# A change to a kernel

A Trainium2 kernel in Tile for eight cores. Each change is traced through the code before it is run; then its result is given, and at the end why.

## The inputs

From the reference program:

~~~python
kernel_name = 'mk_xattn_ffn_d1_seqx_r4_c04711'
~~~

The reference program's inputs, by name, type and shape, before any split over the cores:

~~~text
x: bfloat16 [4, 512, 256]
ctx_1024: bfloat16 [4, 512, 256]
L0_xattn_Wq: bfloat16 [256, 256]
L0_xattn_bq: bfloat16 [256]
L0_xattn_Wk: bfloat16 [256, 256]
L0_xattn_bk: bfloat16 [256]
L0_xattn_Wv: bfloat16 [256, 256]
L0_xattn_bv: bfloat16 [256]
L0_xattn_Wo: bfloat16 [256, 256]
L0_xattn_bo: bfloat16 [256]
L0_ffn_w1: bfloat16 [1024, 256]
L0_ffn_b1: bfloat16 [1024]
L0_ffn_w2: bfloat16 [256, 1024]
L0_ffn_b2: bfloat16 [256]
~~~

## The kernel

This version passes the check below.

~~~python
import numpy as np
import concourse.bass as bass
import concourse.tile as tile
from concourse import mybir
from concourse.libnrt import (
    PhysicalAddress,
    get_dma_mask_from_physical,
    logical_to_physical_core_id,
)
from concourse.kernels.custom_comms.operand import DstId, remote_transfer
BF = mybir.dt.bfloat16
FP16 = mybir.dt.float16
F32 = mybir.dt.float32
ALU = mybir.AluOpType
ACT = mybir.ActivationFunctionType
AX = mybir.AxisListType
ENG = mybir.EngineType
ALL8 = ("core_a", "core_b", "hbm")
L = 512
MAGIC = 1536.0
def input_shard_spec():
    batch = (("core_a", "core_b"), None, None)
    return {
        "x": batch,
        "ctx_1024": batch,
        "L0_xattn_Wq": ("hbm", None),
        "L0_xattn_bq": ("hbm",),
        "L0_xattn_Wk": ("hbm", None),
        "L0_xattn_bk": ("hbm",),
        "L0_xattn_Wv": ("hbm", None),
        "L0_xattn_bv": ("hbm",),
        "L0_ffn_w1": (ALL8, None),
        "L0_ffn_w2": (None, ALL8),
    }
def _tables():
    p = np.arange(128)
    m = np.arange(128)
    fwd = np.zeros((128, 2, 2, 2, 128))
    for tt in range(2):
        t = (2 * p + tt)[:, None]
        for par in range(2):
            ang = 2 * np.pi * (((2 * m + par)[None, :] * t) % L) / L
            fwd[:, tt, par, 0] = np.cos(ang)
            fwd[:, tt, par, 1] = np.sin(ang)
        fwd[:, tt, 0, 1, 0] = (-1.0) ** t[:, 0]
    fwd /= 16.0
    inv = np.zeros((128, 2, 3, 256))
    tau = np.arange(256)[None, :]
    for par in range(2):
        ang = 2 * np.pi * (((2 * m + par)[:, None] * tau) % L) / L
        inv[:, 0, par] = 2 * np.cos(ang)
        inv[:, 1, par] = 2 * np.sin(ang)
    inv[0, 0, 0] = 1.0
    inv[0, 1, 0] = (-1.0) ** tau[0]
    inv[:, :, 2] = -inv[:, :, 1]
    ident = np.eye(128)
    head = (p[:, None] // 16 == np.arange(8)[None, :]).astype(float)
    ind = np.zeros((128, 4, 32))
    ind[:, 0] = np.concatenate([head, head, head, head], 1)
    ind[:, 1] = np.concatenate([head, -head, head, -head], 1)
    ind[:, 2:4] = -ind[:, 0:2]
    dm = np.zeros((128, 16))
    for h in range(8):
        dm[h, h] = dm[8 + h, h] = 0.5
        dm[h, 8 + h] = 0.5
        dm[8 + h, 8 + h] = -0.5
    row = np.zeros((128, 128))
    row[0, 0] = L / 16.0
    f16 = np.float16
    sel = np.zeros((128, 128))
    for h in range(8):
        sel[h, h::8] = 1.0
    e0 = np.zeros((128, 128))
    e0[0] = 1.0
    cst = np.concatenate([ident, np.zeros((128, 128)), ind.reshape(128, 128), dm, row, sel, e0], 1).astype(f16)
    cst[:, 128:256] = (np.eye(128).astype(np.uint16) * 0x3F80).view(f16)
    return fwd.reshape(128, 1024).astype(f16), inv.reshape(128, 1536).astype(f16), cst
def kernel(tc, ins, outs):
    nc = tc.nc
    with (
        tc.sbuf_pool(name="sb", bufs=1) as sb,
        tc.psum_pool(name="psA", bufs=2) as psA,
        tc.psum_pool(name="psB", bufs=3) as psB,
        tc.psum_pool(name="psC", bufs=2) as psC,
        tc.psum_pool(name="psF", bufs=1) as psF,
        tc.manual_schedule(engines={ENG.PE, ENG.DVE, ENG.Activation, ENG.Pool}),
    ):
        _body(tc, nc, ins, outs, sb, psA, psB, psC, psF)
def _body(tc, nc, ins, outs, sb, psA, psB, psC, psF):
    out = outs[0]
    fwd_np, inv_np, cst_np = _tables()
    fwd_d = nc.inline_tensor(fwd_np, name="dft_fwd")
    inv_d = nc.inline_tensor(inv_np, name="dft_inv")
    cst_d = nc.inline_tensor(cst_np, name="consts")
    NC = cst_np.shape[1]
    x_d, ctx_d = ins["x"], ins["ctx_1024"]
    V, S, G, T = nc.vector, nc.scalar, nc.gpsimd, nc.tensor
    def row(ap):
        return ap.unsqueeze(0)
    def t(shape, dt, name):
        return sb.tile(shape, dt, name=name)
    def pa(shape, dt, name):
        return psA.tile(shape, dt, name=name, tag="A")
    def pb(shape, dt, name):
        return psB.tile(shape, dt, name=name, tag="B")
    def pcc(shape, dt, name):
        return psC.tile(shape, dt, name=name, tag="C")
    x_sb = t([128, 4, 256], BF, "x_sb")
    c_sb = t([128, 4, 256], BF, "c_sb")
    fwd = t([128, 2, 2, 2, 128], FP16, "fwd")
    inv = t([128, 2, 3, 256], FP16, "inv")
    cst = t([128, NC], FP16, "cst")
    wkq = t([128, 2, 256], BF, "wkq")
    wv = t([128, 256], BF, "wv")
    wo = t([128, 2, 256], BF, "wo")
    w12 = t([128, 2, 256], BF, "w12")
    bqk = t([128, 3, 128], BF, "bqk")
    b2 = t([128, 256], BF, "b2")
    bo = t([128, 256], BF, "bo")
    b1 = t([128, 1024], BF, "b1")
    xo = t([128, 2, 256], BF, "xo")
    def half(ap, h):
        return ap[0, h * 256 : (h + 1) * 256, :].rearrange("(p t) d -> p (t d)", t=2)
    def hv(tl, h):
        return tl[:, 2 * h : 2 * h + 2, :].rearrange("p t d -> p (t d)")
    dma = nc.sync.dma_start
    dma(hv(x_sb, 0), half(x_d, 0))
    dma(hv(x_sb, 1), half(x_d, 1))
    dma(
        c_sb[:].rearrange("p (h t) d -> p h (t d)", h=2),
        ctx_d[0, :, :].rearrange("(h p t) d -> p h (t d)", h=2, t=2),
    )
    dma(fwd[:].rearrange("p a b c d -> p (a b c d)"), fwd_d[:, :])
    dma(cst[:], cst_d[:, :])
    dma(w12[:, 0], ins["L0_ffn_w1"][:, :])
    dma(w12[:, 1].rearrange("p (t f) -> p t f", t=2), ins["L0_ffn_w2"][:, :].rearrange("(t p) f -> p t f", p=128))
    dma(wkq[:, 0], ins["L0_xattn_Wk"][:, :])
    dma(wkq[:, 1], ins["L0_xattn_Wq"][:, :])
    dma(wv[:], ins["L0_xattn_Wv"][:, :].rearrange("(h k) d -> k h d", k=16))
    dma(wo[:], ins["L0_xattn_Wo"][:, :].rearrange("(t p) c -> p t c", p=128))
    dma(bqk[:, 1, :], row(ins["L0_xattn_bk"][:]).broadcast_to([128, 128]))
    dma(bqk[:, 0, :], row(ins["L0_xattn_bq"][:]).broadcast_to([128, 128]))
    dma(bqk[:, 2, :], row(ins["L0_xattn_bv"][:]).broadcast_to([128, 128]))
    dma(inv[:].rearrange("p a b c -> p (a b c)"), inv_d[:, :])
    pid = nc.sync.partition_id()
    dma(xo[:], x_d[0, bass.ds((pid % 2) * 256, 256), :].rearrange("(t p) d -> p t d", p=128))
    dma(bo[:], row(ins["L0_xattn_bo"][:]).broadcast_to([128, 256]))
    dma(b2[:], row(ins["L0_ffn_b2"][:]).broadcast_to([128, 256]))
    dma(b1[:], row(ins["L0_ffn_b1"][:]).broadcast_to([128, 1024]))
    id16 = cst[:, 0:128]
    ident = cst[:, 128:256].bitcast(BF)
    ind = cst[:, 256:384].rearrange("p (a b) -> p a b", a=4)
    dmask = cst[0:16, 384:400]
    dc0 = cst[:, 400:528]
    sel = cst[0:16, 528:656]
    ones0 = cst[:, 656:784]
    zf = t([128, 512], BF, "zf")
    V.memset(zf[:], 0.0)
    eps = t([128, 1], F32, "eps")
    V.memset(eps[:], 1e-5)
    warm = t([128, 1], F32, "warm")
    S.preload_act_table_set("natural_log_exp_and_others")
    ones_f = t([128, 128], F32, "ones_f")
    G.memset(ones_f[:], 1.0 / (1024 * 256))
    mcol = t([128, 1], BF, "mcol")
    G.memset(mcol[:], -1.0 / 256)
    self_ = t([16, 128], F32, "self")
    mhalf = t([128, 1], F32, "mhalf")
    G.memset(mhalf[:], -0.5)
    pf = psF.tile([128, 512], F32, name="pf")
    def fill(n, cols=512):
        for _ in range(n):
            T.matmul(pf[:, 0:cols], lhsT=zf[:, 0:128], rhs=zf[:, 0:cols], start=True, stop=True)
    absall = t([128, 8, 2], F32, "absall")
    wall = t([128, 8, 512], BF, "wall")
    oall = t([128, 2, 256], FP16, "oall")
    yall = t([128, 2, 8, 256], BF, "yall")
    cm = tc.collective(
        replica_groups=[list(range(8))],
        shared_outs=[absall[:], wall[:], oall[:], yall[:]],
        sems=6,
    )
    cc = cm.__enter__()
    s_abs, s_w, s_pair, s_y0, s_ya, s_yb = cc.sems
    st = t([128, 4, 6], F32, "st")
    mv = t([128, 4, 2], F32, "mv")
    lnv = t([128, 4], F32, "lnv")
    rstd = t([128, 4], F32, "rstd")
    V.bn_stats(st[:, 0, :], x_sb[:, 0, :])
    V.bn_stats(st[:, 1, :], x_sb[:, 1, :])
    V.bn_aggr(mv[:, 0, :], st[:, 0, :])
    V.bn_aggr(mv[:, 1, :], st[:, 1, :])
    V.bn_stats(st[:, 2, :], x_sb[:, 2, :])
    V.bn_stats(st[:, 3, :], x_sb[:, 3, :])
    V.bn_aggr(mv[:, 2, :], st[:, 2, :])
    V.bn_aggr(mv[:, 3, :], st[:, 3, :])
    for hh in range(2):
        r = slice(2 * hh, 2 * hh + 2)
        S.activation(lnv[:, r], mv[:, r, 1], ACT.Ln, bias=eps[:])
        S.activation(rstd[:, r], lnv[:, r], ACT.Exp, scale=-0.5)
    ce = t([128, 2, 256], FP16, "ce")
    cd = t([128, 2, 256], FP16, "cd")
    G.tensor_tensor(ce[:], c_sb[:, 0:2, :], c_sb[:, 2:4, :], ALU.add)
    G.tensor_tensor(cd[:], c_sb[:, 0:2, :], c_sb[:, 2:4, :], ALU.subtract)
    xn = t([128, 4, 256], FP16, "xn")
    for i in range(4):
        V.tensor_scalar(xn[:, i, :], x_sb[:, i, :], mv[:, i, 0:1], rstd[:, i : i + 1], ALU.subtract, ALU.mult)
    xe = t([128, 2, 256], FP16, "xe")
    xd = t([128, 2, 256], FP16, "xd")
    V.tensor_tensor(xe[:], xn[:, 0:2, :], xn[:, 2:4, :], ALU.add)
    V.tensor_tensor(xd[:], xn[:, 0:2, :], xn[:, 2:4, :], ALU.subtract)
    part = t([128, 2], F32, "part")
    junk = t([128, 256], BF, "junk")
    S.activation(junk[:], w12[:, 0], ACT.Abs, accum_out=part[:, 0:1])
    S.activation(junk[:], w12[:, 1], ACT.Abs, accum_out=part[:, 1:2])
    inc = cc.remote_dma_broadcast_einops(absall[:], part[:], remote_sem=s_abs, repeat="R p f -> S p R f")
    def dft_part(pp, par, src):
        for dt_ in range(2):
            for tt in range(2):
                T.matmul(
                    pp[dt_][:, :, par, :],
                    lhsT=src[:, tt, dt_ * 128 : (dt_ + 1) * 128],
                    rhs=fwd[:, tt, par, :, :],
                    start=tt == 0,
                    stop=tt == 1,
                )
    wT = t([128, 3, 2, 128], BF, "wT")
    fill(10)
    cfp = [pb([128, 2, 2, 128], F32, f"cf_ps{d}") for d in range(2)]
    xfp = [pcc([128, 2, 2, 128], F32, f"xf_ps{d}") for d in range(2)]
    dft_part(cfp, 0, ce)
    ps = pa([128, 2, 2, 128], BF, "ps_wT")
    for k in range(2):
        for d in range(2):
            T.transpose(ps[:, k, d, :], wkq[:, k, d * 128 : (d + 1) * 128], ident)
    S.copy(wT[:, 0:2], ps[:])
    dft_part(cfp, 1, cd)
    dft_part(xfp, 0, xe)
    dft_part(xfp, 1, xd)
    psv = pa([128, 2, 128], BF, "ps_wv")
    for d in range(2):
        T.transpose(psv[:, d, :], wv[:, d * 128 : (d + 1) * 128], ident)
    cf = t([128, 2, 2, 2, 128], FP16, "cf")
    S.copy(cf[:, 0], cfp[0][:])
    V.tensor_copy(cf[:, 1], cfp[1][:])
    cc.wait_inc(s_abs, inc, acquire=[absall[:]])
    xf = t([128, 2, 2, 2, 128], FP16, "xf")
    S.copy(xf[:, 0], xfp[0][:])
    S.copy(wT[:, 2], psv[:])
    tot = t([128, 2], F32, "tot")
    V.tensor_reduce(tot[:], absall[:].rearrange("p r k -> p k r"), AX.X, ALU.add)
    V.tensor_copy(xf[:, 1], xfp[1][:])
    def proj(f, k, cs, p):
        for dt_ in range(2):
            T.matmul(
                p[:],
                lhsT=wT[:, k, dt_, :],
                rhs=f[:, dt_, cs],
                start=dt_ == 0,
                stop=dt_ == 1,
            )
            if dt_ == 0 and cs == 0:
                T.matmul(
                    p[:, 0, 0:1],
                    lhsT=bqk[:, 1 - k, :],
                    rhs=dc0[:, 0:1],
                    start=False,
                    stop=False,
                    skip_group_check=True,
                )
    wop = t([128, 2, 256], BF, "wop")
    for j in range(2):
        for ct in range(2):
            G.tensor_copy(
                wop[:, j, ct * 128 : (ct + 1) * 128].rearrange("p (k h) -> p k h", h=8),
                wo[:, j, ct * 128 : (ct + 1) * 128].rearrange("p (h k) -> p k h", k=16),
            )
    K = t([128, 2, 2, 128], FP16, "K")
    KX = t([128, 2, 128], FP16, "KX")
    kf = [pb([128, 2, 128], F32, f"kf{cs}") for cs in range(2)]
    proj(cf, 0, 1, kf[1])
    proj(cf, 0, 0, kf[0])
    S.copy(K[:, 1], kf[1][:])
    S.copy(K[:, 0], kf[0][:])
    pm = pa([128, 2], F32, "pm")
    T.matmul(pm[:], lhsT=ones_f[:], rhs=tot[:], start=True, stop=True)
    def flat(ap):
        return ap.rearrange("p a b -> p (a b)")
    G.tensor_copy(KX[:, 0, 0:1], K[:, 1, 0, 0:1])
    G.memset(K[:, 1, 0, 0:1], 0.0)
    G.tensor_copy(flat(KX[:])[:, 1:256], flat(K[:, 0])[:, 1:256])
    qf = [pcc([128, 2, 128], F32, f"qf{cs}") for cs in range(2)]
    proj(xf, 1, 0, qf[0])
    proj(xf, 1, 1, qf[1])
    mw = t([128, 4], F32, "mw")
    V.tensor_scalar(mw[:, 0:2], pm[:], 1e-5, None, ALU.max)
    thr = t([128, 4], F32, "thr")
    V.tensor_scalar(thr[:, 0:2], mw[:, 0:2], 0.5, None, ALU.mult)
    V.tensor_scalar(thr[:, 2:4], mw[:, 0:2], -0.5, None, ALU.mult)
    qs = t([128, 2, 2, 128], FP16, "qs")
    P1 = t([128, 2, 2, 128], FP16, "P1")
    P2 = t([128, 2, 2, 128], FP16, "P2")
    V.tensor_tensor(P1[:, 0], qf[0][:], K[:, 0], ALU.mult)
    S.copy(qs[:, 1], qf[1][:])
    S.copy(qs[:, 0], qf[0][:])
    V.tensor_tensor(P1[:, 1], qs[:, 1], K[:, 1], ALU.mult)
    V.tensor_tensor(P2[:, 1], qs[:, 1], KX[:], ALU.mult)
    V.tensor_tensor(P2[:, 0], qs[:, 0], K[:, 1], ALU.mult)
    vf = [pb([128, 2, 128], F32, f"vf{cs}") for cs in range(2)]
    for cs in range(2):
        for par in range(2):
            dc = cs == 0 and par == 0
            for dt_ in range(2):
                T.matmul(
                    vf[cs][:, par, :],
                    lhsT=cf[:, dt_, cs, par, :],
                    rhs=wT[:, 2, dt_, :],
                    start=dt_ == 0,
                    stop=dt_ == 1 and not dc,
                )
            if dc:
                T.matmul(
                    vf[cs][:, par, :],
                    lhsT=dc0,
                    rhs=bqk[:, 2, :].rearrange("p (h k) -> p k h", k=16),
                    start=False,
                    stop=True,
                )
    Vv = t([128, 2, 2, 128], FP16, "Vv")
    VX = t([128, 2, 128], FP16, "VX")
    S.copy(Vv[:, 0], vf[0][:])
    S.copy(Vv[:, 1], vf[1][:])
    xb = t([128, 2, 256], F32, "xb")
    G.tensor_tensor(xb[:], xo[:], bo[:].unsqueeze(1).broadcast_to([128, 2, 256]), ALU.add)
    xm = t([128, 2], F32, "xm")
    xc0 = t([128, 2, 256], FP16, "xc0")
    for i in range(2):
        S.activation(junk[:], xb[:, i], ACT.Copy, scale=-1.0 / 256, accum_out=xm[:, i : i + 1])
    for i in range(2):
        S.activation(xc0[:, i], xb[:, i], ACT.Identity, bias=xm[:, i : i + 1])
    G.tensor_copy(VX[:], Vv[:, 0])
    G.tensor_copy(VX[0:1, 0, :], Vv[0:1, 1, 0, :])
    G.memset(Vv[0:1, 1, 0, :], 0.0)
    pP = pa([128, 2, 2, 32], F32, "pP")
    for cs, P in ((0, P1), (1, P2)):
        for par in range(2):
            for j in range(2) if cs == 0 else (1, 0):
                T.matmul(
                    pP[:, cs, par, :],
                    lhsT=P[:, j, par, :],
                    rhs=ind[:, par + (2 if cs and j == 0 else 0), :],
                    start=j == cs,
                    stop=j == 1 - cs,
                )
    Psb = t([128, 2, 2, 32], FP16, "Psb")
    SC = 256.0 / (L * 16)
    gt = t([128, 2, 256], BF, "gt")
    lt = t([128, 2, 256], BF, "lt")
    qw = t([128, 2, 256], BF, "qw")
    def compare(k):
        V.tensor_scalar(lt[:, k], w12[:, k], thr[:, 2 + k : 3 + k], None, ALU.is_lt)
        V.tensor_scalar(gt[:, k], w12[:, k], thr[:, k : k + 1], None, ALU.is_gt)
    compare(0)
    fill(1)
    V.tensor_scalar(Psb[:], pP[:], SC, None, ALU.mult)
    compare(1)
    V.tensor_tensor(qw[:].rearrange("p a b -> p (a b)"), gt[:].rearrange("p a b -> p (a b)"), lt[:].rearrange("p a b -> p (a b)"), ALU.subtract)
    corr = pa([32, 256], F32, "corr")
    order = [(0, 0), (0, 1), (1, 0), (1, 1)]
    for n, (cs, par) in enumerate(order):
        T.matmul(corr[:], lhsT=Psb[:, cs, par, :], rhs=inv[:, cs, par, :], start=n == 0, stop=n == 3)
    pw = pa([128, 4, 128], BF, "pw12")
    for k in range(4):
        T.transpose(pw[:, k, :], qw[:, k // 2, (k % 2) * 128 : (k % 2) * 128 + 128], ident)
    qwT = t([128, 512], BF, "qwT")
    S.copy(qwT[:], pw[:].rearrange("p a b -> p (a b)"))
    inc = cc.remote_dma_broadcast_einops(wall[:], qwT[:], remote_sem=s_w, repeat="R p f -> S p R f")
    pwo = pcc([128, 2, 256], BF, "pwo")
    pwm = pcc([128, 2], F32, "pwm")
    for ct in range(2):
        for j in range(2):
            T.transpose(pwo[:, ct, j * 128 : (j + 1) * 128], wop[:, j, ct * 128 : (ct + 1) * 128], ident)
    for ct in range(2):
        for j in range(2):
            T.matmul(pwm[:, ct : ct + 1], lhsT=wop[:, j, ct * 128 : (ct + 1) * 128], rhs=mcol[:], start=j == 0, stop=j == 1)
    fill(3)
    V.tensor_copy(self_[:], sel)
    v16 = t([32, 16], F32, "v16")
    v8 = t([32, 8], F32, "v8")
    V.max(v16[:, 0:8], corr[:])
    swap = [(i ^ 8) for i in range(32)]
    V.stream_shuffle(v16[:, 8:16], v16[:, 0:8], swap)
    nb = t([32, 1], F32, "nb")
    V.tensor_reduce(nb[:], v16[:], AX.X, ALU.max, negate=True)
    V.max(v8[:], v16[:])
    Ex = t([16, 256], FP16, "Ex")
    S.activation(Ex[:], corr[0:16, :], ACT.Exp, bias=nb[0:16, :])
    E6 = t([16, 6], F32, "E6")
    ssum = t([16, 1], F32, "ssum")
    S.activation(E6[:], v8[0:16, 0:6], ACT.Exp, bias=nb[0:16, :], accum_out=ssum[:])
    W = t([16, 256], FP16, "W")
    V.scalar_tensor_tensor(W[:], corr[0:16, :], v8[0:16, 5:6], Ex[:], ALU.is_ge, ALU.mult)
    woT = t([128, 2, 256], BF, "woT")
    woC = t([128, 2, 256], FP16, "woC")
    wom = t([128, 2], F32, "wom")
    S.copy(wom[:], pwm[:])
    S.copy(woT[:], pwo[:])
    for ct in range(2):
        S.activation(woC[:, ct], pwo[:, ct], ACT.Identity, bias=wom[:, ct : ct + 1])
    pW = pa([128, 2, 16], F32, "pW")
    for tt in range(2):
        T.matmul(pW[:, tt, :], lhsT=W[:].rearrange("h (p t) -> h t p", t=2)[:, tt, :], rhs=dmask, start=True, stop=True)
    WT = t([128, 2, 16], FP16, "WT")
    V.tensor_copy(WT[:], pW[:])
    pF = pa([128, 2, 2, 8], F32, "pF")
    for cs in range(2):
        for par in range(2):
            for tt in range(2):
                T.matmul(
                    pF[:, cs, par, :],
                    lhsT=fwd[:, tt, par, cs, :],
                    rhs=WT[:, tt, par * 8 : par * 8 + 8],
                    start=tt == 0,
                    stop=tt == 1,
                )
    prs = pa([128, 1], F32, "prs")
    T.matmul(prs[:], lhsT=self_[:], rhs=ssum[:], start=True, stop=True)
    fill(2)
    Fs = t([128, 2, 2, 8], FP16, "Fs")
    V.tensor_copy(Fs[:], pF[:])
    PA = t([128, 2, 2, 128], FP16, "PA")
    PB = t([128, 2, 2, 128], FP16, "PB")
    RI = t([128, 2, 2, 128], FP16, "RI")
    def hk(ap):
        return ap.rearrange("p a (k h) -> p a k h", h=8)
    def bc(cs):
        return Fs[:, cs].unsqueeze(2).broadcast_to([128, 2, 16, 8])
    V.tensor_tensor(hk(PA[:, 0]), hk(Vv[:, 0]), bc(0), ALU.mult)
    V.tensor_tensor(hk(PB[:, 0]), hk(Vv[:, 1]), bc(1), ALU.mult)
    G.tensor_tensor(hk(PB[:, 1]), hk(VX[:]), bc(1), ALU.mult)
    V.tensor_tensor(hk(PA[:, 1]), hk(Vv[:, 1]), bc(0), ALU.mult)
    V.tensor_tensor(RI[:, 0], PA[:, 0], PB[:, 0], ALU.subtract)
    rc = t([128, 1], F32, "rc")
    V.reciprocal(rc[:], prs[:])
    V.tensor_tensor(RI[:, 1], PA[:, 1], PB[:, 1], ALU.add)
    osb = t([128, 2, 256], FP16, "osb")
    po = [pcc([128, 256], F32, f"po{hf}") for hf in range(2)]
    for cs in range(2):
        for hf in range(2):
            for par in range(2):
                T.matmul(
                    po[hf][:],
                    lhsT=RI[:, cs, par, :],
                    rhs=inv[:, cs, par + (hf if par else 0), :],
                    start=cs + par == 0,
                    stop=cs + par == 2,
                )
    S.activation(osb[:, 0], po[0][:], ACT.Copy, scale=rc[:])
    V.tensor_scalar(osb[:, 1], po[1][:], rc[:], None, ALU.mult)
    S.preload_act_table_set("gelu_and_others")
    for arm in tc.SwitchCoreId([ENG.Pool], n=128):
        me = arm.logical % 8
        node = arm.node_id_4 & 1
        transfers = []
        taken = 0
        for hf in (0, 1):
            pd = logical_to_physical_core_id(arm.logical - me % 2 + hf, node, trn_type="TRN2")
            to = PhysicalAddress.from_phys(pd)
            free = get_dma_mask_from_physical(arm.pa.phys, pd) & ~taken
            eng = [e for e in range(16) if free >> e & 1][:8]
            mask = sum(1 << e for e in eng)
            taken |= mask
            assert len(eng) == 8
            transfers.append(
                remote_transfer(
                    dst_ids=[DstId(rid=to.rid, pnc=to.pnc)],
                    dma_engine_mask=mask,
                    remote_sem=s_pair.sem,
                    src=osb[:, hf],
                    dst=oall[:, me % 2],
                )
            )
        cc.remote_dma_fused(transfers)
    cc.wait_inc(s_pair, 16, acquire=[oall[:]])
    cc.wait_inc(s_w, inc, acquire=[wall[:]])
    xc = [pcc([128, 256], F32, f"xc{i}") for i in range(2)]
    xs = [pb([128, 256], F32, f"xs{i}") for i in range(2)]
    xr = pb([128, 2, 256], F32, "xr")
    def head(p, i):
        T.matmul(p[:], lhsT=id16, rhs=xc0[:, i, :], start=True, stop=False)
    def heads(p, i):
        for s in range(2):
            T.matmul(p[:], lhsT=oall[:, s, i * 128 : (i + 1) * 128], rhs=woC[:, s, :], start=False, stop=s == 1)
    for i in range(2):
        head(xs[i], i)
        head(xc[i], i)
    fill(6)
    for i in range(2):
        heads(xs[i], i)
        heads(xc[i], i)
    for i in range(2):
        T.matmul(xr[:, i], lhsT=ones0, rhs=bo[:], start=True, stop=False)
        T.matmul(xr[:, i], lhsT=ones0, rhs=b2[:], start=False, stop=False)
        T.matmul(xr[:, i], lhsT=ident, rhs=xo[:, i, :], start=False, stop=False)
        for s in range(2):
            T.matmul(xr[:, i], lhsT=oall[:, s, i * 128 : (i + 1) * 128], rhs=woT[:, s, :], start=False, stop=s == 1)
    fill(2)
    xqT = t([128, 2, 2, 128], BF, "xqT")
    x1b = t([128, 2, 256], F32, "x1b")
    xsq = t([128, 256], BF, "xsq")
    mx = [t([128, 8], F32, f"mx_{i}") for i in range(2)]
    q16 = [t([128, 256], FP16, f"q16_{i}") for i in range(2)]
    xq = [t([128, 256], BF, f"xq_{i}") for i in range(2)]
    def var(i):
        S.activation(xsq[:], xs[i][:], ACT.Square, accum_out=mx[i][:, 1:2])
        G.tensor_scalar(mx[i][:, 2:3], mx[i][:, 1:2], (1.0 + 1e-5) / 256, 1e-10, ALU.mult, ALU.add)
        G.tensor_tensor(mx[i][:, 3:4], mx[i][:, 2:3], mhalf[:], ALU.pow)
    def amax(i):
        V.tensor_reduce(mx[i][:, 0:1], xc[i][:], AX.X, ALU.max, apply_absolute_value=True)
    def step(i):
        V.tensor_scalar(mx[i][:, 4:5], mx[i][:, 0:1], 1e-10, 1.0 / 127.0, ALU.max, ALU.mult)
    def inv_step(i):
        V.reciprocal(mx[i][:, 5:6], mx[i][:, 4:5])
    def quant(i):
        V.tensor_scalar(q16[i][:], xc[i][:], mx[i][:, 5:6], MAGIC, ALU.mult, ALU.add)
    def deq(i):
        V.scalar_tensor_tensor(mx[i][:, 6:7], mx[i][:, 4:5], mx[i][:, 3:4], mw[:, 0:1], ALU.mult, ALU.mult)
    def scaled(i):
        V.tensor_scalar(xq[i][:], q16[i][:], -MAGIC, mx[i][:, 6:7], ALU.add, ALU.mult)
    px = [pa([128, 2, 128], BF, f"px_{i}") for i in range(2)]
    def turn(i):
        for d in range(2):
            T.transpose(px[i][:, d, :], xq[i][:, d * 128 : (d + 1) * 128], ident)
        S.copy(xqT[:, i], px[i][:])
    var(0)
    var(1)
    amax(0)
    step(0)
    amax(1)
    inv_step(0)
    step(1)
    quant(0)
    inv_step(1)
    deq(0)
    scaled(0)
    quant(1)
    deq(1)
    scaled(1)
    S.copy(x1b[:].rearrange("p a b -> p (a b)"), xr[:].rearrange("p a b -> p (a b)"))
    ph = {}
    def bias1(i, n):
        ph[i, n] = pb([128, 512], F32, f"ph_{i}{n}")
        T.matmul(ph[i, n][:], lhsT=ones0, rhs=b1[:, n * 512 : (n + 1) * 512], start=True, stop=False)
    bias1(0, 0)
    bias1(0, 1)
    turn(0)
    h = t([128, 2, 1024], BF, "h")
    am = t([128, 2, 8], F32, "am")
    sq = t([128, 1024], BF, "sq")
    hq = t([128, 2, 1024], FP16, "hq")
    hT = t([128, 2, 8, 128], BF, "hT")
    y = t([128, 2, 256], BF, "y")
    pt = {}
    def ffn1(i, n):
        for d in range(2):
            T.matmul(
                ph[i, n][:],
                lhsT=xqT[:, i, d, :],
                rhs=wall[:, 4 * n : 4 * n + 4, d * 128 : (d + 1) * 128],
                start=False,
                stop=d == 1,
            )
        S.activation(h[:, i, n * 512 : (n + 1) * 512], ph[i, n][:], ACT.Gelu)
    FLOOR = 1e-5 * 1e-5**0.5
    def absmax(i, n):
        V.tensor_reduce(am[:, i, n : n + 1], h[:, i, n * 512 : (n + 1) * 512], AX.X, ALU.max, apply_absolute_value=True)
        if n == 0:
            V.tensor_scalar(am[:, i, 2:3], am[:, i, 0:1], FLOOR, None, ALU.max)
    def scale(i):
        V.tensor_scalar(am[:, i, 3:4], am[:, i, 1:2], am[:, i, 2:3], 1.0 / 127.0, ALU.max, ALU.mult)
        V.reciprocal(am[:, i, 4:5], am[:, i, 3:4])
        V.tensor_scalar(hq[:, i], h[:, i], am[:, i, 4:5], MAGIC, ALU.mult, ALU.add)
    def transposes(i):
        pt[i] = [pa([128, 3, 128], FP16, f"pt_{i}0"), pa([128, 5, 128], FP16, f"pt_{i}1")]
        for f in range(8):
            p = pt[i][0][:, f, :] if f < 3 else pt[i][1][:, f - 3, :]
            T.transpose(p, hq[:, i, f * 128 : (f + 1) * 128], id16)
    def ffn2(i):
        py = pcc([128, 256], F32, f"py_{i}")
        for f in range(8):
            T.matmul(py[:], lhsT=hT[:, i, f, :], rhs=wall[:, f, 256:512], start=f == 0, stop=f == 7)
        return py
    def rms_a(i):
        S.activation(sq[:], h[:, i], ACT.Square, accum_out=am[:, i, 5:6])
    def rms_b(i):
        G.tensor_scalar(am[:, i, 5:6], am[:, i, 5:6], 1.0 / 1024.0, 1e-5, ALU.mult, ALU.add)
        G.tensor_tensor(am[:, i, 6:7], am[:, i, 5:6], mhalf[:], ALU.pow)
        G.tensor_tensor(am[:, i, 6:7], am[:, i, 6:7], am[:, i, 3:4], ALU.mult)
        G.tensor_tensor(am[:, i, 7:8], am[:, i, 6:7], mw[:, 1:2], ALU.mult)
    ov = out[:, :, :].rearrange("b (s i p) d -> p i (b s) d", s=2, i=2)
    def gather(i, pieces):
        for arm in tc.SwitchCoreId([ENG.Pool, ENG.SP], n=256):
            me = arm.logical % 8
            node = arm.node_id_4 & 1
            phys = [logical_to_physical_core_id(arm.logical - me + r, node, trn_type="TRN2") for r in range(8)]
            to = PhysicalAddress.from_phys(phys[0])
            masks = [get_dma_mask_from_physical(q, phys[0]) for q in phys]
            if not me:
                nc.sync.dma_start(ov[:, i, 0], y[:, i])
            for r, sem in pieces:
                if me:
                    cc.remote_dma_fused(
                        [
                            remote_transfer(
                                dst_ids=[DstId(rid=to.rid, pnc=to.pnc)],
                                dma_engine_mask=masks[me],
                                remote_sem=sem.sem,
                                src=y[r, i],
                                dst=yall[r, i, me],
                            )
                        ]
                    )
                else:
                    cc.wait_inc(sem, sum(bin(m).count("1") for m in masks[1:]), acquire=[yall[r, i]])
                    nc.sync.dma_start(ov[r, i, 1:8], yall[r, i, 1:8])
    bias1(1, 0)
    ffn1(0, 0)
    turn(1)
    ffn1(0, 1)
    bias1(1, 1)
    rms_a(0)
    ffn1(1, 0)
    ffn1(1, 1)
    absmax(0, 0)
    absmax(0, 1)
    scale(0)
    transposes(0)
    rms_b(0)
    absmax(1, 0)
    S.activation(hT[:, 0, 0:3], pt[0][0][:], ACT.Copy, bias=-MAGIC)
    V.tensor_scalar(hT[:, 0, 3:8], pt[0][1][:], -MAGIC, None, ALU.add)
    rms_a(1)
    absmax(1, 1)
    scale(1)
    py0 = ffn2(0)
    transposes(1)
    S.activation(hT[:, 1, 0:3], pt[1][0][:], ACT.Copy, bias=-MAGIC)
    V.scalar_tensor_tensor(y[:, 0], py0[:], am[:, 0, 7:8], x1b[:, 0], ALU.mult, ALU.add)
    V.tensor_scalar(hT[:, 1, 3:8], pt[1][1][:], -MAGIC, None, ALU.add)
    rms_b(1)
    gather(0, [(slice(0, 128), s_y0)])
    py1 = ffn2(1)
    V.scalar_tensor_tensor(y[:, 1], py1[:], am[:, 1, 7:8], x1b[:, 1], ALU.mult, ALU.add)
    gather(1, [(slice(0, 64), s_ya), (slice(64, 128), s_yb)])
    cm.__exit__(None, None, None)
~~~

## The check

Each version is built for the chip and then run in the instruction-level simulator with its race detector on. The run must end, and the outputs must be finite and agree with the reference within bounds. A version can fail by a data race, a semaphore race, a deadlock, NaN or inf, wrong values, a read of memory that it has not written, or a refusal by the build. The simulator fills memory that was never written with NaN and refuses most reads of bytes that still belong to an earlier tile. Tile gives a tile its slot at its first write; tiles of one tag take their slots in the order in which the code first writes them, while other ready work may be reordered; a deadlock over slots is found when the kernel is built.

## Change 1, to the kernel above

~~~diff
--- before.py
+++ after.py
@@ -178,10 +178,10 @@
     cm = tc.collective(
         replica_groups=[list(range(8))],
         shared_outs=[absall[:], wall[:], oall[:], yall[:]],
-        sems=6,
+        sems=5,
     )
     cc = cm.__enter__()
-    s_abs, s_w, s_pair, s_y0, s_ya, s_yb = cc.sems
+    s_abs, s_w, s_pair, s_y0, s_y1 = cc.sems
     st = t([128, 4, 6], F32, "st")
     mv = t([128, 4, 2], F32, "mv")
     lnv = t([128, 4], F32, "lnv")
@@ -246,10 +246,10 @@
     cc.wait_inc(s_abs, inc, acquire=[absall[:]])
     xf = t([128, 2, 2, 2, 128], FP16, "xf")
     S.copy(xf[:, 0], xfp[0][:])
-    S.copy(wT[:, 2], psv[:])
     tot = t([128, 2], F32, "tot")
     V.tensor_reduce(tot[:], absall[:].rearrange("p r k -> p k r"), AX.X, ALU.add)
     V.tensor_copy(xf[:, 1], xfp[1][:])
+    V.tensor_copy(wT[:, 2], psv[:])
     def proj(f, k, cs, p):
         for dt_ in range(2):
             T.matmul(
@@ -334,10 +334,6 @@
     G.tensor_tensor(xb[:], xo[:], bo[:].unsqueeze(1).broadcast_to([128, 2, 256]), ALU.add)
     xm = t([128, 2], F32, "xm")
     xc0 = t([128, 2, 256], FP16, "xc0")
-    for i in range(2):
-        S.activation(junk[:], xb[:, i], ACT.Copy, scale=-1.0 / 256, accum_out=xm[:, i : i + 1])
-    for i in range(2):
-        S.activation(xc0[:, i], xb[:, i], ACT.Identity, bias=xm[:, i : i + 1])
     G.tensor_copy(VX[:], Vv[:, 0])
     G.tensor_copy(VX[0:1, 0, :], Vv[0:1, 1, 0, :])
     G.memset(Vv[0:1, 1, 0, :], 0.0)
@@ -383,7 +379,7 @@
     for ct in range(2):
         for j in range(2):
             T.matmul(pwm[:, ct : ct + 1], lhsT=wop[:, j, ct * 128 : (ct + 1) * 128], rhs=mcol[:], start=j == 0, stop=j == 1)
-    fill(3)
+    fill(5)
     V.tensor_copy(self_[:], sel)
     v16 = t([32, 16], F32, "v16")
     v8 = t([32, 8], F32, "v8")
@@ -407,6 +403,10 @@
     S.copy(woT[:], pwo[:])
     for ct in range(2):
         S.activation(woC[:, ct], pwo[:, ct], ACT.Identity, bias=wom[:, ct : ct + 1])
+    for i in range(2):
+        S.activation(junk[:], xb[:, i], ACT.Copy, scale=-1.0 / 256, accum_out=xm[:, i : i + 1])
+    for i in range(2):
+        S.activation(xc0[:, i], xb[:, i], ACT.Identity, bias=xm[:, i : i + 1])
     pW = pa([128, 2, 16], F32, "pW")
     for tt in range(2):
         T.matmul(pW[:, tt, :], lhsT=W[:].rearrange("h (p t) -> h t p", t=2)[:, tt, :], rhs=dmask, start=True, stop=True)
@@ -425,7 +425,7 @@
                 )
     prs = pa([128, 1], F32, "prs")
     T.matmul(prs[:], lhsT=self_[:], rhs=ssum[:], start=True, stop=True)
-    fill(2)
+    fill(4)
     Fs = t([128, 2, 2, 8], FP16, "Fs")
     V.tensor_copy(Fs[:], pF[:])
     PA = t([128, 2, 2, 128], FP16, "PA")
@@ -494,7 +494,7 @@
     for i in range(2):
         head(xs[i], i)
         head(xc[i], i)
-    fill(6)
+    fill(3)
     for i in range(2):
         heads(xs[i], i)
         heads(xc[i], i)
@@ -504,7 +504,6 @@
         T.matmul(xr[:, i], lhsT=ident, rhs=xo[:, i, :], start=False, stop=False)
         for s in range(2):
             T.matmul(xr[:, i], lhsT=oall[:, s, i * 128 : (i + 1) * 128], rhs=woT[:, s, :], start=False, stop=s == 1)
-    fill(2)
     xqT = t([128, 2, 2, 128], BF, "xqT")
     x1b = t([128, 2, 256], F32, "x1b")
     xsq = t([128, 256], BF, "xsq")
@@ -531,18 +530,21 @@
     def turn(i):
         for d in range(2):
             T.transpose(px[i][:, d, :], xq[i][:, d * 128 : (d + 1) * 128], ident)
-        S.copy(xqT[:, i], px[i][:])
+        if i == 0:
+            S.copy(xqT[:, i], px[i][:])
+        else:
+            V.tensor_copy(xqT[:, i], px[i][:])
     var(0)
     var(1)
     amax(0)
     step(0)
-    amax(1)
     inv_step(0)
-    step(1)
     quant(0)
-    inv_step(1)
     deq(0)
     scaled(0)
+    amax(1)
+    step(1)
+    inv_step(1)
     quant(1)
     deq(1)
     scaled(1)
@@ -625,25 +627,25 @@
                     nc.sync.dma_start(ov[r, i, 1:8], yall[r, i, 1:8])
     bias1(1, 0)
     ffn1(0, 0)
+    ffn1(0, 1)
     turn(1)
-    ffn1(0, 1)
     bias1(1, 1)
-    rms_a(0)
     ffn1(1, 0)
     ffn1(1, 1)
+    rms_a(0)
+    rms_b(0)
     absmax(0, 0)
     absmax(0, 1)
     scale(0)
     transposes(0)
-    rms_b(0)
     absmax(1, 0)
     S.activation(hT[:, 0, 0:3], pt[0][0][:], ACT.Copy, bias=-MAGIC)
-    V.tensor_scalar(hT[:, 0, 3:8], pt[0][1][:], -MAGIC, None, ALU.add)
-    rms_a(1)
+    S.activation(hT[:, 0, 3:8], pt[0][1][:], ACT.Copy, bias=-MAGIC)
     absmax(1, 1)
     scale(1)
     py0 = ffn2(0)
     transposes(1)
+    rms_a(1)
     S.activation(hT[:, 1, 0:3], pt[1][0][:], ACT.Copy, bias=-MAGIC)
     V.scalar_tensor_tensor(y[:, 0], py0[:], am[:, 0, 7:8], x1b[:, 0], ALU.mult, ALU.add)
     V.tensor_scalar(hT[:, 1, 3:8], pt[1][1][:], -MAGIC, None, ALU.add)
@@ -651,5 +653,5 @@
     gather(0, [(slice(0, 128), s_y0)])
     py1 = ffn2(1)
     V.scalar_tensor_tensor(y[:, 1], py1[:], am[:, 1, 7:8], x1b[:, 1], ALU.mult, ALU.add)
-    gather(1, [(slice(0, 64), s_ya), (slice(64, 128), s_yb)])
+    gather(1, [(slice(0, 128), s_y1)])
     cm.__exit__(None, None, None)
~~~

### Trace

1. The hunks, in order.
- `sems=6` becomes `sems=5`; `s_ya, s_yb` become `s_y1`.
- The copy of `psv` into `wT[:, 2]` moves from Activation to Vector, after the copy of `xf[:, 1]`.
- The `xm` and `xc0` loops move from after `xb` to after `woC`, all on Activation.
- `fill` counts change: 3 to 5, 2 to 4, 6 to 3, and one `fill(2)` goes (PE, bank of `pf`).
- `turn(1)` copies `px_1` into `xqT[:, 1]` on Vector.
- `amax(1)`, `step(1)`, `inv_step(1)` move behind `scaled(0)` on Vector.
- `ffn1(0, 1)` now precedes `turn(1)`; tags A and B.
- `rms_a(0)` moves behind `ffn1(1, 1)`, and `rms_b(0)` moves up to sit right behind it, ahead of `absmax(0, 0)`; both touch `am`.
- `hT[:, 0, 3:8]` is now written by Activation; `rms_a(1)` moves behind `transposes(1)`.
- `gather(1, ...)` uses one piece of 128 partitions.

2. Semaphores. The unpack takes five names from five. In `gather(1)`, `me` = 1..7 each send one transfer of `y[0:128, 1]` on `s_y1`, and core 0 waits for the sum of the bit counts of `masks[1:]`, then stores `ov[0:128, 1, 1:8]`. `gather(0)` does the same on `s_y0`, so the two rounds share no counter. No use of `s_ya` or `s_yb` remains. The count matches its single round.

3. `wT[:, 2]`. Does any reader come before the new writer? The readers are the `vf` matmuls, `rhs=wT[:, 2, dt_, :]`, written much later than `V.tensor_copy(wT[:, 2], psv[:])`. Tag A has two slots: `ps_wT` and `ps_wv` hold them, `pm` takes the first after `S.copy(wT[:, 0:2], ps[:])`, and `pP` needs the one from `psv`. Vector's copy waits for PE transposes issued before `proj`, and for nothing that follows `pP`. VectorE may read PSUM at bf16 by the Trainium skill's PSUM page. This closes.

4. `xm` and `xc0`. `xb` is a Pool product finished without any need of Activation. At the new place Activation runs wom, woT, woC, then two Copy passes into `junk` with `accum_out=xm`, then two Identity passes into `xc0`. The first reader is `head(p, i)`, `rhs=xc0[:, i, :]`, after the pair exchange. `junk` earlier served the two Abs calls on the same engine and nobody reads it. Tag C: `po0` and `po1` take the slots of `pwo` and `pwm`, whose last reads (woC, wom) precede the moved loops. Closed by the later position of `head`.

5. Fills. They write only `pf`, with `start=True, stop=True` each, and nothing reads that bank. Removing or adding them drops no wait.

6. Vector reorder in the quantizer. First trip: `amax(0)`, `step(0)`, `inv_step(0)`, `quant(0)`, `deq(0)`, `scaled(0)`. Column 0 yields 4, 4 yields 5, `q16` uses 5, `deq` uses 4 and 3 (3 from Pool in `var(0)`), `scaled` uses 6. Second trip: `amax(1)` to `scaled(1)` with the same chain in `mx[1]`. Every column is written before it is read.

7. Tags B and A in the FFN. B holds `xs0`, `xs1`, `xr`; `ph_00`, `ph_01`, `ph_10` follow, the last after `S.copy(x1b...)`, and `ph_11` needs a slot that the gelu of `ph_00` or `ph_01` frees. PE now runs `bias1(1, 0)`, both `ffn1(0, n)`, `turn(1)`, `bias1(1, 1)`; Activation runs x1b copy, `px_0` copy, gelu 00, gelu 01. No cycle there. Tag A: `px_1` is read by Vector before any `absmax`; `pt_00` and `pt_01` take the slots of `px_0` and `px_1`. `pt_10` and `pt_11` follow the reads of `pt_00` and `pt_01`, both now on Activation ahead of the copy from `pt_10`. `rms_a(1)` between waits only for `h[:, 1]` and, through `sq`, for `rms_a(0)`, all earlier on Activation. No deadlock shows.

8. `rms_a(0)` and `rms_b(0)`, columns of `am[:, 0]`. Does every operand of `rms_b(0)` have an earlier writer?
- `rms_a(0)` writes column 5 from `h[:, 0]`: `accum_out=am[:, i, 5:6]`.
- `rms_b(0)` first line reads and writes 5; second line reads 5 and writes 6. Both are supplied.
- Third line: `G.tensor_tensor(am[:, i, 6:7], am[:, i, 6:7], am[:, i, 3:4], ALU.mult)` reads column 3.
- The only line that writes column 3 is in `scale(i)`: `V.tensor_scalar(am[:, i, 3:4], am[:, i, 1:2], am[:, i, 2:3], 1.0 / 127.0, ALU.max, ALU.mult)`.
In the old text `scale(0)` stood ahead of `rms_b(0)`. In the new text the order is `rms_a(0)`, `rms_b(0)`, `absmax(0, 0)`, `absmax(0, 1)`, `scale(0)`.

9. Could the dependency tracking repair that? It follows program order: the Pool read of column 3 comes first, and the Vector write becomes a write after a read, which must wait for Pool. So the read sees the bytes as they were before `scale(0)`. `am` is one tile of `sb`, created once under its own name, with no memset and no loop round that would leave an older value. In the written order columns 0, 1 and 2 are also written later, which does not matter to this read. Column 3 of `am[:, 0]` on 128 partitions has never been written at that moment.

10. Consequence. The unwritten value is NaN in the simulator. Column 6 then 7 would carry it, and `V.scalar_tensor_tensor(y[:, 0], py0[:], am[:, 0, 7:8], ...)` would spread it over the half `y[:, 0]` on each core. For `i` = 1 the order stays sound: `scale(1)` and `rms_a(1)` both precede `rms_b(1)`.

11. Remaining places. `S.activation(hT[:, 0, 3:8], pt[0][1][:], ACT.Copy, bias=-MAGIC)` has the same form as its neighbour for `0:3`, over 5 × 128 elements, and ScalarE may read PSUM at any dtype by the PSUM page. `sq` is written by `rms_a` on one engine only.

12. Weighing. Steps 2 to 7 and 11 leave no fault. Step 8 is met on every schedule, since program order itself places the read of `am[:, 0, 3:4]` before its only writer. The forecast is a failure at that Pool multiply, a read of memory never written; NaN in the output is the same fault seen later.

Verdict before the run: it reads memory that it has not written, or goes out of bounds (chance of passing: 3 in 100).

### Result

The version read memory that it had not written, or went out of bounds.

~~~text
concourse.bass_interp.WorkerFailure: Worker process crashed during simulation: 1 (exit code 1), 2 (exit code 1), 3 (exit code 1), 4 (exit code 1), 5 (exit code 1), 6 (exit code 1), 7 (exit code 1), 8 (exit code 1)
Worker 1 raised RuntimeError: Attempt to read data for sbuf tensor am_635 (id: 90) accessed memory that's uninitialized
(The other workers' errors are in this exception's `raised`, and on stderr.)
~~~

## Trying a fix

Step 8 found this fault: worker 1's refused read of am_635 (id: 90) fits column 3 of am[:, 0], which rms_b(0) reads before scale(0) writes it. The repair must put rms_b(0) after scale(0); the move of rms_a(0) can stay.

~~~diff
--- before.py
+++ after.py
@@ -634,9 +634,9 @@
     ffn1(1, 1)
     rms_a(0)
-    rms_b(0)
     absmax(0, 0)
     absmax(0, 1)
     scale(0)
     transposes(0)
+    rms_b(0)
     absmax(1, 0)
     S.activation(hT[:, 0, 0:3], pt[0][0][:], ACT.Copy, bias=-MAGIC)
~~~

With scale(0) ahead, the third line of rms_b(0) finds column 3 written, column 5 comes from rms_a(0), and column 7 is ready before y[:, 0] reads it. Pool has no other work there until gather(0), so no cycle arises and no slot is added. The remaining risk is a fault hidden behind the crash, in the single-piece gather(1) or the reordered tags A and B, but both appear sound in the order of the code. Chance of passing: 93 in 100.

The patched version passed the check.

The run confirms that `rms_b(0)` behind `scale(0)` closes the fault; it was not run on a chip. The patch cures the fault and gives up only the early place of `rms_b(0)`. `rms_b(1)` already stands behind `scale(1)`, so no other place needs mending. The forecast's "Pool has no other work there until gather(0)" is false: `rms_b(1)` stands between them, ahead of `gather(0, ...)`.

## Why change 1 failed

Dependencies follow the written order, so a write that comes later waits for the read and cannot supply it; the rule comes from Tile's tracking. Before the change the Pool multiply stood behind `scale(0)`, and that place alone protected it.

A chip would be harmed: the multiply would take whatever SBUF held, and column 7 scales `py0` into `y[:, 0]`. Not run on a chip.

The trace in hindsight. The forecast before the first run was right. Step 8 decided it by listing a writer for each operand of `rms_b(0)`; step 9 showed that tracking keeps the read ahead of the write. One phrase of step 4 is too broad: the operands of `xb` owe nothing to Activation, but in the written order Pool reaches that add behind the `KX` copies, which read the `K` that Activation writes; those `K` copies stand earlier on Activation, so the step's conclusion holds. The message confirms `am` but not the column or the instruction, so step 8's column rests on the code. Step 10's NaN in `y[:, 0]` was not run, because the read itself was refused. The failing version was built, which rules out a deadlock over slots, but its run stopped at that read and left the rest of steps 2 to 7 and 11 open; the patched version, which differs only in the place of `rms_b(0)`, passed and closes them for the simulator. The trace named no second fault, and none showed.

To carry over. When a call is moved above others that share a tile with it, list each part of the tile that it reads and find that part's writer above the new place; a tracker orders a read before a later write and will not supply the value.
